# Ten-pass graph network: convolutions, a gate, edge attention and residual rounds

A Trainium2 kernel in raw Bass, and a series of changes to it. Each change is traced through the code, then its result is given.

The kernel runs ten passes over 102400 node rows, taken as `NG` = 100 groups of 1024 rows. On the fast path `steps` runs each engine's `fast` as a software pipeline, in which a stage at offset `off` handles group `n - off`. The `sync` engine loads and stores rows, `gpsimd` gathers neighbour rows into `ring`, `tensor` aggregates and multiplies, and `scalar` and `vector` evacuate, normalise and activate. After `CONV_RES` an edge loop takes 392 tiles of 128 edges in 98 rounds of 4 slots and scatter-adds exponential weights and messages into the tables of `payloads`, which `gpsimd` sums in `ATT_RES`. Semaphore counts order the engines: `after` for compute stages, `landed` for loads and stores, and `scattered[q]` for the scatter of each slot.

## The inputs

The reference program's inputs, by name, type and shape:

~~~text
x: float32 [100000, 64]
src: int32 [50000]
dst: int32 [50000]
L0_gnn_W1: float32 [64, 64]
L0_gnn_b1: float32 [64]
L0_gnn_W2: float32 [64, 64]
L0_gnn_b2: float32 [64]
L0_gnn_Wg: float32 [64, 128]
L0_gnn_bg: float32 [64]
L1_gnn_W1: float32 [64, 64]
L1_gnn_b1: float32 [64]
L1_gnn_W2: float32 [64, 64]
L1_gnn_b2: float32 [64]
L2_gnn_Wq: float32 [64, 64]
L2_gnn_Wk: float32 [64, 64]
L2_gnn_Wv: float32 [64, 64]
L3_gnn_W: float32 [64, 64]
L3_gnn_b: float32 [64]
L3_gnn_gamma: float32 [64]
L3_gnn_beta: float32 [64]
~~~

## The kernel

This version passes the check below. Parts that the changes do not touch are left out, as marked.

~~~python
from contextlib import ExitStack
import concourse.bass as bass
from concourse import mybir
ALU = mybir.AluOpType
ACT = mybir.ActivationFunctionType
AX_X = mybir.AxisListType.X
F32 = mybir.dt.float32
BF16 = mybir.dt.bfloat16
I32 = mybir.dt.int32
P = 128
D = 64
HEADS = 4
DH = D // HEADS
GB = 8
N_NODES = 100000
N_EDGES = 50000
NG = -(-N_NODES // (P * GB))
NG += -NG % 4
NROW = NG * P * GB
NBLK = NG * GB
U = 4
NT = -(-N_EDGES // P)
NT += -NT % U
NIT = NT // U
PAD_KEY = 1 << 20
PAY = D + HEADS
PT = 2
W2 = GB * D
HB = GB // 2
RB = 8
AHEAD = 3
BACK = 3
TP = NT // 4
S4 = 4
FULL = (NIT - AHEAD) // S4
(FIRST, CONV_A, CONV_GATE, CONV_B, CONV_RES, ATT_RES, ROUND_A, ROUND_B, ROUND_C, LAST) = range(10)
CONVS = (CONV_A, CONV_GATE, CONV_B, CONV_RES, ROUND_A, ROUND_B, ROUND_C, LAST)
ROUNDS = (ROUND_A, ROUND_B, ROUND_C, LAST)
READS_X = (FIRST, CONV_GATE, CONV_RES, ATT_RES, LAST)
WRITES_X = (CONV_GATE, CONV_RES, ATT_RES)
LN_RELU = (FIRST, CONV_GATE, CONV_RES, ATT_RES)
LINKS = {FIRST: 6, CONV_A: 2, CONV_GATE: 16, CONV_B: 2, CONV_RES: 9, ATT_RES: 9, ROUND_A: 10, ROUND_B: 10, ROUND_C: 10, LAST: 10}
def gnn_kernel(nc, x, src, dst, dst_row, src_row, wt, bias, out):
    with ExitStack() as ctx:
        def sb(name, shape, dt=F32):
            return ctx.enter_context(nc.sbuf_tensor(name, shape, dt))
        def ps(name, shape, dt=F32):
            return ctx.enter_context(nc.psum_tensor(name, shape, dt))
        def sem(name):
            return ctx.enter_context(nc.semaphore(name))
        table = [nc.dram_tensor(f"table{k}", [NROW, D], F32).ap() for k in range(10)]
        total = [nc.dram_tensor(f"total{k}", [NROW + P, D], F32).ap() for k in range(10)]
        sel_d = nc.dram_tensor("sel_d", [NG, P, 2 * GB * P], BF16).ap()
        payloads = [nc.dram_tensor(f"payload{q}", [NROW + P, PAY], F32).ap() for q in range(PT)]
        payload = payloads[0]
        xres = [nc.dram_tensor(f"xres{k}", [NROW, D], F32).ap() for k in range(3)]
        key = {"src": sb("src_key", [P, NT], I32), "dst": sb("dst_key", [P, NT], I32)}
# ... lines 58 to 91 left out
        rstd = sb("rstd", [P, S4, GB])
        rden = sb("rden", [P, S4, GB, HEADS])
        sel = sb("sel", [P, S4, 2 * GB, P], BF16)
        pay_more = sel[:].rearrange("p a k n -> p (a k n)").bitcast(F32)[:, 0:(PT - 1) * 2 * GB * PAY].rearrange("p (j u c) -> p j u c", j=PT - 1, u=2)
        idx_f = sb("idx_f", [P, S4, U], I32)
        ring = sb("ring", [P, RB * U + 1, D])
        sel32 = sb("sel32", [P, 2, 2 * GB, P])
# ... lines 99 to 144 left out
        hits2 = xnew[:].rearrange("p a c -> p (a c)")[:, 0:2 * NBLK]
        NAMES = ("row_in pchain c1 c2 oht_ready oht_used flag_ready fast_wt "
                 "f_idx f_sel f_agg f_add f_trans f_evac f_mm f_z f_sqin f_sq f_var f_std f_pre f_x f_out "
                 "f_cat f_gtr f_gev f_gmm f_gin f_gate chz chx chr chn chf sel_made go const_in iota mask prep oh_ready oh_used deg_done root_done norm_done zero_ready zero_out zero_pay f_pay "
                 "chain dchain sq_ready std_ready "
                 "trans_done aT_ready y_ready y_used cat_ready catT_psum catT_ready g_ready gate_ready "
                 "t_ready x_ready idx_ready "
# ... lines 152 to 169 left out
        def grp(tab, g, w=D):
            return tab[0:NROW, :].rearrange("(g p s) d -> g p (s d)", p=P, s=GB)[bass.ds(g, 1) if not isinstance(g, int) else slice(g, g + 1)].rearrange("g p c -> p (g c)")
        def col(t, g):
            return t[:, bass.ds(g * GB, GB)].unsqueeze(2).to_broadcast([P, GB, D])
        def b3(ap):
            return ap.rearrange("p (s d) -> p s d", s=GB)
        def spread(ap):
            return ap.unsqueeze(2).to_broadcast([P, GB, D])
        def vec(k):
            return bsb[:, k, :].unsqueeze(1).to_broadcast([P, GB, D])
        def before(k, kinds):
            return NG * sum(1 for j in range(k) if j in kinds)
        def n_loads(k):
            return (k in CONVS) + (k in READS_X) + (k == CONV_GATE) + (k == ATT_RES)
        def loads_before(k):
            return 16 * (NG // 2) * sum(n_loads(j) for j in range(k))
        def n_tstores(k):
            return 1 if k in (LAST, CONV_RES) else 2
        def tstores_before(k):
            return 16 * (NG // 2) * sum(n_tstores(j) for j in range(k))
        def xstores_before(k):
            return 16 * (NG // 2) * sum(1 for j in range(k) if j in WRITES_X)
        KINDS = {ev: CONVS for ev in "f_agg f_add f_trans f_evac f_mm f_sel f_idx".split()}
# ... lines 193 to 198 left out
        PER_BATCH = ("f_idx",)
        def upto(ev, k, m):
            return (NIT if ev in PER_BATCH else NG) * sum(1 for j in range(k) if j in KINDS[ev]) + m + 1
        def after(eng, ev, k, m, lag=0):
            if isinstance(m, int) and m < lag:
                return
            eng.wait_ge(s[ev], upto(ev, k, m - lag))
        def landed(eng, sems, kinds, k, m, u, turn, each=1, lag=0):
            if isinstance(m, int) and m < lag:
                return
            eng.wait_ge(sems[u], 16 * (each * (turn - lag // S4 + 1) + NG // S4 * sum(dmas(j, kinds) for j in range(k))))
        def raw_before(k, q):
            return sum(1 for j in range(k) if j in CONVS) * len(range(q, NIT, S4))
        def dmas(j, kinds):
            return kinds.get(j, 0)
        X_LOADS = {k: 1 + PT * (k == ATT_RES) for k in READS_X}
        T0_LOADS = {CONV_GATE: 1}
        OWN_LOADS = {k: 1 for k in CONVS}
        T_STORES = {k: 1 for k in range(10)}
        X_STORES = {k: 1 for k in WRITES_X}
        def x_part(k):
            return {CONV_GATE: 5, FIRST: 0, ATT_RES: 0}.get(k, 2)
        def steps(eng, k, body):
            lo = -(-(x_part(k) + 1 + S4) // S4)
            hi = FULL if k in CONVS else NG // S4 - 1
            for n in range(lo * S4):
                body(k, n, n % S4, n // S4)
            with eng.Fori(lo, hi) as it:
                for u in range(S4):
                    body(k, it * S4 + u, u, it)
            for n in range(hi * S4, NG + x_part(k) + 4):
                body(k, n, n % S4, n // S4)
        def at(n, u, it, off):
            m = n - off
            return (not isinstance(m, int)) or 0 <= m < NG, m, (u - off) % S4, it + (u - off) // S4
        ZERO_PAY = PT * (NG + 1)
        SCATTERS = 16 * NIT
        def links_before(k):
            return sum(NG * LINKS[j] for j in range(k))
        LEAD = 3
        def edge_steps(eng, body):
            def static(n):
                return lambda off: (0 <= n + off < NT, (n + off) // U, (n + off) % U)
            def dynamic(t, q):
                return lambda off: (True, t + (q + off) // U, (q + off) % U)
            for n in range(-IDX_LEAD, U):
                body(static(n))
            with eng.Fori(1, NIT - 1) as t:
                for q in range(U):
                    body(dynamic(t, q))
            for n in range(NT - U, NT + 2):
                body(static(n))
        IDX_LEAD = LEAD
        def slot_scattered(eng, q, t, a=0):
            if not (isinstance(t, int) and t == 0 and a == 0):
                eng.wait_ge(scattered[q], SCATTERS * a + 16 * t)
        BIAS = {CONV_A: 0, CONV_GATE: 1, CONV_B: 2, CONV_RES: 3, ROUND_A: 4, ROUND_B: 4, ROUND_C: 4, LAST: 4}
        B_GATE, B_GAMMA, B_BETA = 5, 6, 7
        pG = pB[1]
        def y_bank(k, q):
            return pB[0] if k == CONV_GATE else pB[q % 2]
        @block.sync
        def _(sp):
            n = 0
            for t, a in ((key["src"], src), (key["dst"], dst)):
                sp.dma_start(t[:], a).then_inc(s["const_in"], 16)
            sp.wait_ge(s["zero_ready"], 1)
            for k in range(4):
                for h in range(2):
                    sp.dma_start(wsb[h * D:(h + 1) * D, k, h * D:(h + 1) * D], wt[k * D:(k + 1) * D, :]).then_inc(s["const_in"], 16)
            for h in range(2):
                sp.dma_start(wround[h * D:(h + 1) * D, h * D:(h + 1) * D], wt[4 * D:5 * D, :]).then_inc(s["const_in"], 16)
# ... lines 271 to 277 left out
            def load(k, g, u, base):
# ... lines 279 to 283 left out
                if k in READS_X:
                    a = x if k in (FIRST, CONV_GATE) else xres[WRITES_X.index(k) - 1 if k != LAST else 2]
                    sp.dma_start(xt[:, u, :], grp(a, g)).then_inc(loaded[u], 16)
                if k == CONV_GATE:
                    sp.dma_start(t0[:, u, :], grp(table[FIRST], g)).then_inc(loaded[u], 16)
                if k == ATT_RES:
                    sp.dma_start(pay_in[:, u, :], grp(payload, g)).then_inc(loaded[u], 16)
            def store(k, g, u, base):
                if k in WRITES_X:
# ... lines 293 to 295 left out
                if k == LAST:
                    sp.dma_start(grp(out, g), tnew[:, u, :]).then_inc(stored_t[u], 16)
                else:
                    sp.dma_start(grp(table[k], g), tnew[:, u, :]).then_inc(stored_t[u], 16)
                    if n_tstores(k) == 2:
                        sp.dma_start(grp(total[k], g), tnew[:, u, :]).then_inc(stored_t[u], 16)
            def edge_rows(k, t, a):
                rows = src_row if k == CONV_RES else dst_row
                for q in range(U):
                    sp.wait_ge(s["idx_ready"], NT * a + t * U + q + 1)
                    sp.dma_start(krow[:, q, :], rows[bass.ds(t * U + q, 1), :].rearrange("a e -> (a e)").partition_broadcast(P)).then_inc(krow_in[q], 16)
            sp.dma_start(rowlay, dst_row.rearrange("(c p) e -> p c e", p=TP)).then_inc(s["row_in"], 16)
            for j in range(2):
                for h in range(2):
                    sp.dma_start(wgp[h * D:(h + 1) * D, j, h * D:(h + 1) * D], wt[(5 + j) * D:(6 + j) * D, :]).then_inc(s["row_in"], 16)
            with sp.Fori(0, NG // 2) as h:
                for u in range(2):
                    sp.wait_ge(s["sel_made"], h * 2 + u + 1)
                    sp.dma_start(sel_d[bass.ds(h * 2 + u, 1)].rearrange("a p c -> p (a c)"), sel[:, u].rearrange("p k n -> p (k n)")).then_inc(sel_out[u], 16)
            for u in range(2):
                sp.wait_ge(sel_out[u], 16 * (NG // 2))
            def fast_loads(k, n, u, it):
                if k in CONVS:
                    live, m, q, turn = at(n, u, it, -2)
                    if live:
                        after(sp, "f_sel", k, m, S4)
                        sp.dma_start(sel[:, q].rearrange("p k n -> p (k n)"), sel_d[m:m + 1].rearrange("a p c -> p (a c)") if isinstance(m, int) else sel_d[bass.ds(m, 1)].rearrange("a p c -> p (a c)")).then_inc(sel_in[q], 16)
                        after(sp, "f_add", k, m, S4)
                        sp.dma_start(own[:, q, :], grp(table[k - 1], m)).then_inc(own_in[q], 16)
                if k == CONV_GATE:
                    live, m, q, turn = at(n, u, it, -1)
                    if live:
                        after(sp, "f_cat", k, m, S4)
                        sp.dma_start(t0[:, q, :], grp(table[FIRST], m)).then_inc(t0_in[q], 16)
                if k in READS_X:
                    live, m, q, turn = at(n, u, it, x_part(k) - 2 - (k in CONVS))
                    if live:
                        after(sp, "f_out" if k == LAST else "f_x" if k in WRITES_X else "f_sqin", k, m, S4)
                        a = x if k in (FIRST, CONV_GATE) else xres[WRITES_X.index(k) - 1 if k != LAST else 2]
                        sp.dma_start(xt[:, q, :], grp(a, m)).then_inc(x_in[q], 16)
                        if k == ATT_RES:
                            sp.dma_start(pay_in[:, q, :], grp(payload, m)).then_inc(x_in[q], 16)
                            after(sp, "f_pay", k, m, 2)
                            for j in range(1, PT):
                                sp.dma_start(pay_more[:, j - 1, q % 2, :], grp(payloads[j], m)).then_inc(x_in[q], 16)
            def fast(k, n, u, it):
                fast_loads(k, n, u, it)
                live, m, q, turn = at(n, u, it, x_part(k) + 3)
                if live:
                    if k in WRITES_X:
                        after(sp, "f_x", k, m)
                        sp.dma_start(grp(xres[WRITES_X.index(k)], m), xnew[:, q, :]).then_inc(st_x[q], 16)
                    after(sp, "f_out", k, m)
                    sp.dma_start(grp(out if k == LAST else table[k], m), tnew[:, q, :]).then_inc(st_t[q], 16)
            def pass_stored(eng, sems, kinds, k):
                for q in range(S4):
                    eng.wait_ge(sems[q], 16 * (NG // S4) * sum(dmas(j, kinds) for j in range(k + 1)))
            sp.wait_ge(s["flag_ready"], 1)
            even = sp.value_load(flag[0:1, 0:1], min_val=0, max_val=1)
            with sp.If(even == 1):
                for k in range(10):
                    for n in (-2, -1):
                        fast_loads(k, n, n, 0)
                    steps(sp, k, fast)
                    pass_stored(sp, st_t, T_STORES, k)
                    if k in WRITES_X:
                        pass_stored(sp, st_x, X_STORES, k)
                    if k == CONV_RES:
                        with sp.Fori(0, NIT) as t:
                            edge_rows(k, t, 0)
                        for q in range(U):
                            sp.wait_ge(scattered[q], SCATTERS)
            with sp.Else():
              for k in range(10):
# ... lines 370 to 377 left out
                  if k != LAST:
                      with sp.Fori(0, NIT) as t:
                          edge_rows(k, t, k)
                      if k == CONV_RES:
                          sp.wait_ge(s["zero_pay"], 16 * ZERO_PAY)
                      for q in range(U):
                          sp.wait_ge(scattered[q], SCATTERS * (k + 1))
                      if k in WRITES_X:
                          for u in range(2):
# ... lines 387 to 390 left out
        def _(pool):
            nc.gpsimd.iota(bits[:, 0, :].rearrange("p c -> p c")[:, 0:1], [[0, 1]], base=NROW, channel_multiplier=1).then_inc(s["iota"], 1)
            nc.gpsimd.iota(iota_b[:], [[1, NBLK]], base=0, channel_multiplier=0, allow_small_or_imprecise_dtypes=True).then_inc(s["iota"], 1)
            nc.gpsimd.memset(ident[:], 0.0).then_inc(s["mask"], 1)
            nc.gpsimd.memset(lower[:], 1.0).then_inc(s["mask"], 1)
            pool.wait_ge(s["mask"], 2)
            nc.gpsimd.affine_select(out=ident[:], in_=ident[:], compare_op=ALU.not_equal, fill=1.0, base=0,
                                    pattern=[[-1, P]], channel_multiplier=1).then_inc(s["mask"], 1)
            nc.gpsimd.affine_select(out=lower[:], in_=lower[:], compare_op=ALU.is_gt, fill=0.0, base=0,
                                    pattern=[[-1, P]], channel_multiplier=1).then_inc(s["mask"], 1)
            def gather(k, a, n, q, t):
                pool.wait_ge(s["idx_ready"], NT * a + U * t + q + 1 + U)
                pool.wait_ge(s["sum_done"], NT * a + U * t + q + 1)
                pool.sem_inc(s["go"], 1)
                if k == CONV_RES:
                    pool.indirect_dma_start(msg[:, q, 0:D], None, table[k], bass.IndirectOffsetOnAxis(ap=idx_g[:, q, 0:1], axis=0)).then_inc(gathered[q], 16)
                    pool.indirect_dma_start(msg[:, q, D:2 * D], None, table[k], bass.IndirectOffsetOnAxis(ap=idx_g[:, q, 1:2], axis=0)).then_inc(gathered[q], 16)
                else:
                    pool.indirect_dma_start(msg[:, q, 0:D], None, table[k], bass.IndirectOffsetOnAxis(ap=idx_g[:, q, 0:1], axis=0)).then_inc(gathered[q], 16)
            def scatter(k, a, q, t, apart=False):
                pool.wait_ge(s["sum_used"], NT * a + U * t + q + 1 + U)
                if apart:
                    if q >= PT:
                        pool.wait_ge(scattered[q - PT], 16 * (t + 1))
                    else:
                        slot_scattered(pool, q - PT + U, t)
                elif q:
                    pool.wait_ge(scattered[q - 1], SCATTERS * a + 16 * t + 16)
                else:
                    pool.wait_ge(scattered[U - 1], SCATTERS * a + 16 * t)
                w = PAY if k == CONV_RES else D
                pool.sem_inc(s["go"], 1)
                pool.indirect_dma_start(payloads[q % PT if apart else 0] if k == CONV_RES else total[k], bass.IndirectOffsetOnAxis(ap=idx_s[:, q:q + 1], axis=0),
                                        summed[:, q, 0:w], None, compute_op=ALU.add).then_inc(scattered[q], 16)
            nc.gpsimd.iota(tiles_p[:], [[TP, 4]], base=0, channel_multiplier=1, allow_small_or_imprecise_dtypes=True).then_inc(s["iota"], 1)
            nc.gpsimd.iota(base_of[:], [[P, NBLK]], base=0, channel_multiplier=0, allow_small_or_imprecise_dtypes=True).then_inc(s["iota"], 1)
            nc.gpsimd.iota(tile0[:], [[U, NG], [0, GB]], base=0, channel_multiplier=0, allow_small_or_imprecise_dtypes=True).then_inc(s["iota"], 1)
            nc.gpsimd.memset(ones[:], 1.0).then_inc(s["iota"], 1)
            def edge_pass(k, a):
                for q in range(LEAD):
# ... lines 431 to 439 left out
            def fast_gather(k, b, slot):
# ... lines 441 to 444 left out
                pool.sem_inc(s["go"], 1)
                nc.gpsimd.tensor_copy(idx_f[:, q, :], row["src"][:, bass.ds(b * U, U)]).then_inc(s["f_idx"], 1)
                after(pool, "f_idx", k, b)
                pool.sem_inc(s["go"], 1)
                for j in range(U):
                    pool.indirect_dma_start(ring[:, slot * U + j, :], None, table[k - 1], bass.IndirectOffsetOnAxis(ap=idx_f[:, q, j:j + 1], axis=0)).then_inc(raw_in[q], 16)
            def add_payloads(k, m, q, turn):
                landed(pool, x_in, X_LOADS, k, m, q, turn, each=X_LOADS[k])
                pool.sem_inc(s["go"], 1)
                ins = nc.gpsimd.tensor_tensor(pay_in[:, q, :], pay_in[:, q, :], pay_more[:, 0, q % 2, :], ALU.add)
                ins.then_inc(s["f_pay"], 1)
            def fast_edge(tile):
                live, t, q = tile(LEAD)
                if live:
                    gather(CONV_RES, 0, None, q, t)
                live, t, q = tile(-1)
                if live:
                    scatter(CONV_RES, 0, q, t, apart=True)
            pool.wait_ge(s["zero_out"], 16 * 10)
            pool.wait_ge(s["flag_ready"], 1)
            even = pool.value_load(flag[0:1, 0:1], min_val=0, max_val=1)
            with pool.If(even == 1):
                for k in range(10):
                    if k in CONVS:
                        for q in range(S4):
                            pool.wait_ge(st_t[q], 16 * (NG // S4) * k)
                        for b in range(RB):
                            fast_gather(k, b, b)
# ... lines 473 to 477 left out
                    if k == CONV_RES:
                        for q in range(S4):
                            pool.wait_ge(st_t[q], 16 * (NG // S4) * (k + 1))
                        pool.wait_ge(s["zero_pay"], 16 * ZERO_PAY)
                        edge_steps(pool, fast_edge)
                    if k == ATT_RES:
# ... lines 484 to 494 left out
        def _(act):
# ... lines 496 to 504 left out
            def step(k, h, u):
# ... lines 506 to 518 left out
                if k in LN_RELU or k in ROUNDS:
                    c = before(k, LN_RELU + ROUNDS)
                    act.wait_ge(s["sq_ready"], 2 * (c + n) + 1)
                    nc.scalar.activation(sq[:, u, :], xc[:, u, :], ACT.Square).then_inc(s["std_ready"], 1)
                    act.wait_ge(s["sq_ready"], 2 * (c + n) + 2)
                    nc.scalar.activation(std[:, u, :], var[:, u, :], ACT.Sqrt).then_inc(s["std_ready"], 1)
            def edge_q(t, q):
                m = U * t + q
                act.wait_ge(s["hT_done"], m + 1)
                act.wait_ge(s["qkv_done"], m + 1)
                nc.scalar.copy(msgT[:, q, :], pB[q % 2][:, 0:P]).then_inc(s["hT_ready"], 1)
                act.wait_ge(s["qkv_done"], m + 1 + U)
                nc.scalar.copy(qs[:, q, :], pC[q % 2][:, 0:D]).then_inc(s["q_ready"], 1)
            def edge_exp(t, q):
                act.wait_ge(s["att_ready"], U * t + q + 1)
                nc.scalar.activation(pay[:, q, D:PAY], attc[:, q, :], ACT.Exp).then_inc(s["exp_ready"], 1)
            def edge_sums(k, a, t, q):
                act.wait_ge(s["sum_done"], NT * a + U * t + q + 1 + U)
                slot_scattered(act, q, t, a)
                w = PAY if k == CONV_RES else D
                nc.scalar.copy(summed[:, q, 0:w], pA[q % 2][:, 0:w]).then_inc(s["sum_used"], 1)
            def edge(k, a, t):
                for q in range(U):
                    if k == CONV_RES:
                        edge_q(t, q)
                        edge_exp(t, q)
                    edge_sums(k, a, t, q)
            def fast_edge(tile):
                live, t, q = tile(1)
                if live:
                    edge_q(t, q)
                live, t, q = tile(0)
                if live:
                    edge_exp(t, q)
                live, t, q = tile(-1)
                if live:
                    edge_sums(CONV_RES, 0, t, q)
            def fast_select(k, n, u, it):
                live, m, q, turn = at(n, u, it, -1)
                if live and k in CONVS:
                    landed(act, sel_in, OWN_LOADS, k, m, q, turn)
                    after(act, "f_agg", k, m, 2)
                    nc.scalar.copy(sel32[:, q % 2].rearrange("p k n -> p (k n)"), sel[:, q].rearrange("p k n -> p (k n)")).then_inc(s["f_sel"], 1)
            def fast(k, n, u, it):
                fast_select(k, n, u, it)
                r = x_part(k) + 1
                live, m, q, turn = at(n, u, it, r)
                if live and k in LN_RELU + ROUNDS:
                    after(act, "f_var", k, m)
                    nc.scalar.activation(std[:, q, :], var[:, q, :], ACT.Sqrt).then_inc(s["f_std"], 1)
                live, m, q, turn = at(n, u, it, r + 1)
                if live and k in KINDS["f_pre"]:
                    after(act, "f_pre", k, m)
                    landed(act, st_t, T_STORES, k, m, q, turn, lag=S4)
                    for j in range(GB):
                        ins = nc.scalar.mul(tnew[:, q, j * D:(j + 1) * D], xc[:, q, j * D:(j + 1) * D], dinv[:, bass.ds(m * GB + j, 1)])
                    ins.then_inc(s["f_out"], 1)
                live, m, q, turn = at(n, u, it, 1)
                if live and k in CONVS:
                    after(act, "f_trans", k, m)
                    after(act, "f_mm", k, m, 2)
                    nc.scalar.copy(aT[:, q % 2, :], pA[q % 2][:]).then_inc(s["f_evac"], 1)
                if k == CONV_GATE:
                    live, m, q, turn = at(n, u, it, 3)
                    if live:
                        after(act, "f_gtr", k, m)
                        after(act, "f_gmm", k, m, 1)
                        nc.scalar.copy(hhT[:, 0:HB, :].rearrange("p a b -> p (a b)"), pD[0][:])
                        nc.scalar.copy(hhT[:, HB:GB, :].rearrange("p a b -> p (a b)"), pD[1][:]).then_inc(s["f_gev"], 1)
                    live, m, q, turn = at(n, u, it, 4)
                    if live:
                        after(act, "f_gin", k, m)
                        nc.scalar.activation(gate[:, q % 2, :], gate[:, q % 2, :], ACT.Sigmoid).then_inc(s["f_gate"], 1)
                live, m, q, turn = at(n, u, it, x_part(k))
                if live and k in LN_RELU + ROUNDS:
                    after(act, "f_z" if k in ROUNDS else "f_sqin", k, m)
                    after(act, "f_var", k, m, 2)
                    nc.scalar.activation(sq[:, q % 2, :], (z if k in ROUNDS else xc)[:, q, :], ACT.Square).then_inc(s["f_sq"], 1)
            act.sem_inc(s["sum_used"], U)
            act.wait_ge(s["flag_ready"], 1)
            even = act.value_load(flag[0:1, 0:1], min_val=0, max_val=1)
            with act.If(even == 1):
                for k in range(10):
                    if k in CONVS:
                        fast_select(k, -1, -1, 0)
                    steps(act, k, fast)
                    if k == CONV_RES:
                        edge_steps(act, fast_edge)
# ... lines 607 to 615 left out
        def _(dve):
            links = [0]
            def link(ins, name="dchain"):
                links[0] += 1
                ins.then_inc(s[name], 1)
                dve.wait_ge(s[name], links[0])
# ... lines 622 to 625 left out
            nc.vector.memset(ring[:], 0.0)
            nc.vector.memset(wsb[:], 0.0).then_inc(s["zero_ready"], 1)
            dve.wait_ge(s["iota"], 6)
            link(nc.vector.tensor_copy(spare[:], bits[:, 0, 0:1]))
            dve.wait_ge(s["const_in"], 16 * 17)
            for k in ("src", "dst"):
                link(nc.vector.tensor_copy(keyf[k][:], key[k][:]))
# ... lines 633 to 643 left out
            def onehots(t):
                for q in range(U):
                    n = t * U + q
                    dve.wait_ge(s["oh_used"], n + 1)
                    nc.vector.tensor_scalar(onehot_lo[:, q, :], iota_b[:, 0:P], lo[:, bass.ds(n, 1)], None, ALU.is_equal).then_inc(s["oh_ready"], 1)
                    nc.vector.tensor_scalar(onehot_hi[:, q, :], iota_b[:], hi[:, bass.ds(n, 1)], None, ALU.is_equal).then_inc(s["oh_ready"], 1)
# ... lines 650 to 726 left out
                def link(ins):
                    made[0] += 1
                    ins.then_inc(s["chain"], 1)
                    dve.wait_ge(s["chain"], base + made[0])
# ... lines 731 to 740 left out
                def out_free():
                    dve.wait_ge(stored_t[u], tstores_before(k) + 16 * n_tstores(k) * h)
                def x_free():
                    dve.wait_ge(stored_x[u], xstores_before(k) + 16 * h)
# ... lines 745 to 821 left out
            def target(a, t, q):
                slot_scattered(dve, q, t, a)
                nc.vector.tensor_scalar(idx_s[:, q:q + 1], pos[:, q:q + 1], spare[:, 0:1], None, ALU.add)
# ... lines 825 to 836 left out
            def edge(k, a, t):
                for q in range(U):
                    edge_index(k, a, t, q)
                    if k == CONV_RES:
                        edge_weights(t, q)
            def fast_edge(tile):
                live, t, q = tile(IDX_LEAD)
                if live:
                    edge_index(CONV_RES, 0, t, q, late=True)
                live, t, q = tile(0)
                if live:
                    target(0, t, q)
                    edge_weights(t, q)
            dve.sem_inc(s["idx_ready"], U)
            dve.sem_inc(s["t_ready"], 2)
            dve.wait_ge(s["mask"], 4)
            def linker(name, k, m, per):
                made = [0]
                start = CHAINS[name](k) + m * per
                def link(ins):
                    made[0] += 1
                    assert made[0] <= per
                    ins.then_inc(s[name], 1)
                    dve.wait_ge(s[name], start + made[0])
                return link
            Z_LINKS = {CONV_A: 2, CONV_B: 2, CONV_GATE: 3, CONV_RES: 2, ATT_RES: 3, ROUND_A: 1, ROUND_B: 1, ROUND_C: 1, LAST: 1}
            X_LINKS = {k: 3 if k == CONV_GATE else 2 for k in LN_RELU}
            N_LINKS = {k: 2 for k in LN_RELU} | {CONV_RES: 1} | {k: 3 for k in ROUNDS} | {LAST: 4}
            CHAINS = {"chz": lambda k: NG * sum(Z_LINKS.get(j, 0) for j in range(k)),
# ... lines 866 to 868 left out
            def fast(k, n, u, it):
# ... lines 870 to 879 left out
                    after(dve, "f_trans", k, m, 2)
                    landed(dve, own_in, OWN_LOADS, k, m, q, turn)
                    nc.vector.tensor_tensor(asum[:, q % 2, :], pC[q % 2][:], own[:, q, :], ALU.add).then_inc(s["f_add"], 1)
                live, m, q, turn = at(n, u, it, 2)
                if live and k in CONVS:
                    link = linker("chz", k, m, Z_LINKS[k])
                    zt = b3(z[:, q, :])
# ... lines 887 to 894 left out
                    if k in (CONV_A, CONV_B):
                        landed(dve, st_t, T_STORES, k, m, q, turn, lag=S4)
                        nc.vector.scalar_tensor_tensor(b3(tnew[:, q, :]), zt, 0.0, col(dinv, m), ALU.max, ALU.mult).then_inc(s["f_out"], 1)
                    if k == CONV_GATE:
                        landed(dve, t0_in, T0_LOADS, k, m, q, turn)
                        after(dve, "f_gtr", k, m, S4)
                        link(nc.vector.tensor_tensor(b3(h0[:, q, :]), b3(t0[:, q, :]), col(root, m), ALU.mult))
                        nc.vector.scalar_tensor_tensor(hh[:, q, :], z[:, q, :], 0.0, h0[:, q, :], ALU.max, ALU.add).then_inc(s["f_cat"], 1)
                if k == CONV_GATE:
                    live, m, q, turn = at(n, u, it, 4)
                    if live:
                        after(dve, "f_gmm", k, m)
                        nc.vector.tensor_tensor(b3(gate[:, q % 2, :]), b3(pG[:]), vec(B_GATE), ALU.add).then_inc(s["f_gin"], 1)
                live, m, q, turn = at(n, u, it, x_part(k))
                if live and k in LN_RELU:
# ... lines 910 to 913 left out
                    if k == CONV_GATE:
                        after(dve, "f_gate", k, m)
                        link(nc.vector.tensor_tensor(hh[:, q, :], hh[:, q, :], gate[:, q % 2, :], ALU.mult))
                        nc.vector.tensor_tensor(xnew[:, q, :], hh[:, q, :], xt[:, q, :], ALU.add).then_inc(s["f_x"], 1)
                    if k == CONV_RES:
                        nc.vector.scalar_tensor_tensor(xnew[:, q, :], z[:, q, :], 0.0, xt[:, q, :], ALU.max, ALU.add).then_inc(s["f_x"], 1)
                    if k == ATT_RES:
                        lz = linker("chz", k, m, Z_LINKS[k])
# ... lines 922 to 928 left out
                        lz(ins)
                        nc.vector.tensor_tensor(xnew[:, q, :], z[:, q, :], xt[:, q, :], ALU.add).then_inc(s["f_x"], 1)
                    if k in WRITES_X:
                        after(dve, "f_x", k, m)
                    xn = b3((xt if k == FIRST else xnew)[:, q, :])
                    link(nc.vector.tensor_reduce(mean[:, q, :], xn, AX_X, ALU.add))
                    link(nc.vector.tensor_scalar(mean[:, q, :], mean[:, q, :], 1.0 / D, None, ALU.mult))
                    after(dve, "f_out", k, m, S4)
                    nc.vector.tensor_tensor(b3(xc[:, q, :]), xn, spread(mean[:, q, :]), ALU.subtract).then_inc(s["f_sqin"], 1)
                live, m, q, turn = at(n, u, it, x_part(k) + 1)
                if live and k in LN_RELU + ROUNDS:
                    link = linker("chn", k, m, N_LINKS[k])
                    r = rstd[:, q, :]
                    after(dve, "f_std", k, m)
                    link(nc.vector.reciprocal(r, std[:, q, :]))
                    if k in LN_RELU:
                        if k != CONV_RES:
                            link(nc.vector.tensor_tensor(r, r, dinv[:, bass.ds(m * GB, GB)], ALU.mult))
                        landed(dve, st_t, T_STORES, k, m, q, turn, lag=S4)
                        nc.vector.scalar_tensor_tensor(b3(tnew[:, q, :]), b3(xc[:, q, :]), 0.0, spread(r), ALU.max, ALU.mult).then_inc(s["f_out"], 1)
                    else:
                        if k != LAST:
                            after(dve, "f_out", k, m, S4)
                        link(nc.vector.tensor_tensor(b3(xc[:, q, :]), b3(z[:, q, :]), spread(r), ALU.mult))
                        link(nc.vector.tensor_tensor(b3(xc[:, q, :]), b3(xc[:, q, :]), vec(B_GAMMA), ALU.mult))
                        ins = nc.vector.tensor_tensor(b3(xc[:, q, :]), b3(xc[:, q, :]), vec(B_BETA), ALU.add)
                        if k == LAST:
                            link(ins)
                            landed(dve, x_in, X_LOADS, k, m, q, turn)
                            landed(dve, st_t, T_STORES, k, m, q, turn, lag=S4)
                            nc.vector.tensor_tensor(tnew[:, q, :], xc[:, q, :], xt[:, q, :], ALU.add).then_inc(s["f_out"], 1)
                        else:
                            ins.then_inc(s["f_pre"], 1)
            dve.wait_ge(s["flag_ready"], 1)
            even = dve.value_load(flag[0:1, 0:1], min_val=0, max_val=1)
            with dve.If(even == 1):
# ... lines 965 to 977 left out
        def _(pe):
# ... lines 979 to 984 left out
            def count(t, start=False, stop=False):
                for q in range(U):
                    n = t * U + q
                    pe.wait_ge(s["oh_ready"], 2 * n + 2)
                    for hf in range(2):
                        ins = nc.tensor.matmul(pA[hf][:, 0:NBLK // 2], onehot_lo[:, q, :], onehot_hi[:, q, hf * NBLK // 2:(hf + 1) * NBLK // 2],
                                               start=start and q == 0, stop=stop and q == U - 1, skip_group_check=True)
                    ins.then_inc(s["oh_used"], 1)
                if stop:
                    pe.wait_ge(s["oh_used"], NT + U)
                    pe.sem_inc(s["deg_done"], 1)
            count(0, start=True)
# ... lines 997 to 1025 left out
            def edge_products(a, t, q):
                m = U * t + q
                nc.tensor.transpose(pB[q % 2][:, 0:P], msg[:, q, :], ident[:]).then_inc(s["hT_done"], 1)
                pe.wait_ge(s["hT_ready"], m + 1)
                nc.tensor.matmul(pC[q % 2][:, 0:3 * D], msgT[:, q, :], wqkv[:], start=True, stop=True).then_inc(s["qkv_done"], 1)
            def edge_sum(k, a, t, q):
                m = U * t + q
                if k == CONV_RES:
                    pe.wait_ge(s["pay_ready"], m + 1)
                w = PAY if k == CONV_RES else D
                pe.wait_ge(s["sum_used"], NT * a + m + U - 1)
                nc.tensor.matmul(pA[q % 2][:, 0:w], eq[:, q, :], pay[:, q, :] if k == CONV_RES else msg[:, q, 0:D],
                                 start=True, stop=True).then_inc(s["sum_done"], 1)
# ... lines 1039 to 1047 left out
            def fast_edge(tile):
                live, t, q = tile(1)
                if live:
                    pe.wait_ge(gathered[q], 32 * (t + 1))
                    edge_products(0, t, q)
                live, t, q = tile(0)
                if live:
                    edge_sum(CONV_RES, 0, t, q)
# ... lines 1056 to 1070 left out
            Y_USED = {CONV_A: "f_out", CONV_B: "f_out", CONV_GATE: "f_cat", CONV_RES: "f_x"} | {k: "f_z" for k in ROUNDS}
            columns = ring[:].rearrange("p t c -> p (t c)")
            def fast(k, n, u, it):
                live, m, q, turn = at(n, u, it, 0)
                if live and k in CONVS:
                    pe.load(spots, place[0:1, bass.ds(m, 1), :])
                    spot = [pe.snap(r, min_val=0, max_val=(RB * U - 1) * D) for r in spots]
                    if not isinstance(m, int):
                        pe.wait_ge(raw_in[(u + AHEAD) % S4], 16 * U * (it + (u + AHEAD) // S4 + 1 + raw_before(k, (u + AHEAD) % S4)))
                    else:
                        for b in range(0 if m == 0 else m + AHEAD, min(m + AHEAD + 1, NIT)):
                            pe.wait_ge(raw_in[b % S4], 16 * U * (b // S4 + 1 + raw_before(k, b % S4)))
                    after(pe, "f_sel", k, m)
                    after(pe, "f_add", k, m, 2)
                    for j in range(GB):
                        width = P if j < GB - 1 else D
                        for e in range(2):
                            ins = nc.tensor.matmul(pC[q % 2][:, j * D:j * D + width], sel32[:, q % 2, 2 * j + e, :],
                                                   columns[:, bass.ds(spot[2 * j + e], width)],
                                                   start=e == 0, stop=e == 1, skip_group_check=True)
                    ins.then_inc(s["f_agg"], 1)
                live, m, q, turn = at(n, u, it, 1)
                if live and k in CONVS:
                    after(pe, "f_add", k, m)
                    after(pe, "f_evac", k, m, 2)
                    for j in range(HB):
                        ins = nc.tensor.transpose(pA[q % 2][:, j * P:(j + 1) * P], asum[:, q % 2, j * P:(j + 1) * P], ident[:])
                    ins.then_inc(s["f_trans"], 1)
                live, m, q, turn = at(n, u, it, 2)
                if live and k in CONVS:
                    after(pe, "f_evac", k, m)
                    after(pe, Y_USED[k], k, m, 1 if k == CONV_GATE else 2)
                    y = y_bank(k, q)
                    w = wcent[:] if k in ROUNDS else wsb[:, BIAS[k], :]
                    for j in range(HB):
                        ins = nc.tensor.matmul(y[:, j * P:(j + 1) * P], aT[:, q % 2, j * P:(j + 1) * P], w, start=True, stop=True)
                    ins.then_inc(s["f_mm"], 1)
                if k == CONV_GATE:
                    live, m, q, turn = at(n, u, it, 3)
                    if live:
                        after(pe, "f_cat", k, m)
                        after(pe, "f_gev", k, m, 1)
                        for j in range(HB):
                            nc.tensor.transpose(pD[0][:, j * P:(j + 1) * P], hh[:, q, j * P:(j + 1) * P], ident[:])
                        for j in range(HB):
                            ins = nc.tensor.transpose(pD[1][:, j * P:(j + 1) * P], h0[:, q, j * P:(j + 1) * P], ident[:])
                        ins.then_inc(s["f_gtr"], 1)
                    live, m, q, turn = at(n, u, it, 4)
                    if live:
                        after(pe, "f_gev", k, m)
                        after(pe, "f_gin", k, m, 1)
                        for j in range(HB):
                            for part in range(2):
                                ins = nc.tensor.matmul(pG[:, j * P:(j + 1) * P], hhT[:, part * HB + j, :], wgp[:, part, :],
                                                       start=part == 0, stop=part == 1)
                        ins.then_inc(s["f_gmm"], 1)
# ... lines 1127 to 1145 left out
def kernel(**inputs):
# ... lines 1147 to 1167 left out
    args = [nc.dram_tensor(f"in_{n}", v.shape, _mybir.dt.from_np(v.dtype), kind="ExternalInput").ap() for n, v in arrays.items()]
    out = nc.dram_tensor("out_dram", (NROW, D), F32, kind="ExternalOutput").ap()
# ... lines 1170 to 1174 left out
~~~

## The check

Each version is built for the chip and then run in the instruction-level simulator with its race detector on. The run must end, and the outputs must be finite and agree with the reference within bounds. A version can fail by a data race (a PSUM bank conflict among them), a semaphore race, a deadlock, NaN or inf, wrong values, a read of memory that it has not written, or a refusal by the build. The simulator fills memory that was never written with NaN and refuses most reads of bytes that still belong to an earlier tile.

## Change 1, to the kernel above

~~~diff
--- before.py
+++ after.py
@@ -410,10 +410,7 @@
             def scatter(k, a, q, t, apart=False):
                 pool.wait_ge(s["sum_used"], NT * a + U * t + q + 1 + U)
                 if apart:
-                    if q >= PT:
-                        pool.wait_ge(scattered[q - PT], 16 * (t + 1))
-                    else:
-                        slot_scattered(pool, q - PT + U, t)
+                    slot_scattered(pool, q, t, a)
                 elif q:
                     pool.wait_ge(scattered[q - 1], SCATTERS * a + 16 * t + 16)
                 else:
~~~

With `apart` set, `scatter` now waits through `slot_scattered` for its own slot's previous scatter, instead of for the scatter `PT` slots earlier. Two things are to be checked: whether two accumulating DMAs into the same `payloads[q % PT]` are never in flight together, and whether `summed[:, q]` and `idx_s[:, q]` stay unchanged until the scatter that reads them has landed.

Slots 1 and 3 both address `payloads[q % PT if apart else 0]`, which is `payloads[1]`, with `compute_op=ALU.add`. In round `t` slot 1's scatter raises `scattered[1]` to 16 * (t + 1). Slot 3's scatter comes two tiles later, and `slot_scattered(pool, q, t, a)` asks only for `scattered[3]` at 16 * t, its own scatter of the round before. Its `sum_used` wait counts copies into `summed`. Of `scattered[1]` only 16 * t is known, from slot 1's own wait, so both DMAs can be in flight on one table.

The Trainium skill, "DMA: Bandwidth & Descriptors", states that nothing orders DMAs across the 16 engines and that an accumulate loses a write landing between its read and its write. Slots 0 and 2 stand alike in `payloads[0]`.

`summed[:, q]` is written in `edge_sums` after `slot_scattered(act, q, t, a)`, and `idx_s[:, q:q + 1]` in `target` after `slot_scattered(dve, q, t, a)`. Both wait for all 16 increments of the slot's last scatter, so the sources stay put. The shared table is the race.

Verdict: it fails with a data race.

Result: the version failed with a data race.

~~~text
RaceCondition: Single-core race (core 0)
READ(payload1) without proper synchronization with prior op WRITE(payload1) that updates scattered1 to 64, but this READ only waited on scattered1 >= 48. Both are SDMA packets (numbered per (queue, engine) ring, over the whole run, in the order their producers registered them): prior is packet #1617 on SWDGE queue 0 (qPoolDynamic) engine 7; current is packet #1623 on SWDGE queue 0 (qPoolDynamic) engine 4: different SDMA engines of one queue, and nothing but a waited semaphore orders packets across engines. Remedy: wait the earlier DMA's semaphore before issuing the later one, or keep every pac [cut]
[cut]
~~~

## Change 2, to the kernel above

~~~diff
--- before.py
+++ after.py
@@ -24,7 +24,6 @@
 NIT = NT // U
 PAD_KEY = 1 << 20
 PAY = D + HEADS
-PT = 2
 W2 = GB * D
 HB = GB // 2
 RB = 8
@@ -51,7 +50,7 @@
         table = [nc.dram_tensor(f"table{k}", [NROW, D], F32).ap() for k in range(10)]
         total = [nc.dram_tensor(f"total{k}", [NROW + P, D], F32).ap() for k in range(10)]
         sel_d = nc.dram_tensor("sel_d", [NG, P, 2 * GB * P], BF16).ap()
-        payloads = [nc.dram_tensor(f"payload{q}", [NROW + P, PAY], F32).ap() for q in range(PT)]
+        payloads = [nc.dram_tensor(f"payload{q}", [NROW + P, PAY], F32).ap() for q in range(U)]
         payload = payloads[0]
         xres = [nc.dram_tensor(f"xres{k}", [NROW, D], F32).ap() for k in range(3)]
         key = {"src": sb("src_key", [P, NT], I32), "dst": sb("dst_key", [P, NT], I32)}
@@ -92,7 +91,7 @@
         rstd = sb("rstd", [P, S4, GB])
         rden = sb("rden", [P, S4, GB, HEADS])
         sel = sb("sel", [P, S4, 2 * GB, P], BF16)
-        pay_more = sel[:].rearrange("p a k n -> p (a k n)").bitcast(F32)[:, 0:(PT - 1) * 2 * GB * PAY].rearrange("p (j u c) -> p j u c", j=PT - 1, u=2)
+        pay_more = sel[:].rearrange("p a k n -> p (a k n)").bitcast(F32)[:, 0:(U - 1) * 2 * GB * PAY].rearrange("p (j u c) -> p j u c", j=U - 1, u=2)
         idx_f = sb("idx_f", [P, S4, U], I32)
         ring = sb("ring", [P, RB * U + 1, D])
         sel32 = sb("sel32", [P, 2, 2 * GB, P])
@@ -145,7 +144,7 @@
         hits2 = xnew[:].rearrange("p a c -> p (a c)")[:, 0:2 * NBLK]
         NAMES = ("row_in pchain c1 c2 oht_ready oht_used flag_ready fast_wt "
                  "f_idx f_sel f_agg f_add f_trans f_evac f_mm f_z f_sqin f_sq f_var f_std f_pre f_x f_out "
-                 "f_cat f_gtr f_gev f_gmm f_gin f_gate chz chx chr chn chf sel_made go const_in iota mask prep oh_ready oh_used deg_done root_done norm_done zero_ready zero_out zero_pay f_pay "
+                 "f_cat f_gtr f_gev f_gmm f_gin f_gate chz chx chr chn chf sel_made go const_in iota mask prep oh_ready oh_used deg_done root_done norm_done zero_ready zero_out zero_pay f_pay chp "
                  "chain dchain sq_ready std_ready "
                  "trans_done aT_ready y_ready y_used cat_ready catT_psum catT_ready g_ready gate_ready "
                  "t_ready x_ready idx_ready "
@@ -211,7 +210,7 @@
             return sum(1 for j in range(k) if j in CONVS) * len(range(q, NIT, S4))
         def dmas(j, kinds):
             return kinds.get(j, 0)
-        X_LOADS = {k: 1 + PT * (k == ATT_RES) for k in READS_X}
+        X_LOADS = {k: 1 + U * (k == ATT_RES) for k in READS_X}
         T0_LOADS = {CONV_GATE: 1}
         OWN_LOADS = {k: 1 for k in CONVS}
         T_STORES = {k: 1 for k in range(10)}
@@ -231,7 +230,7 @@
         def at(n, u, it, off):
             m = n - off
             return (not isinstance(m, int)) or 0 <= m < NG, m, (u - off) % S4, it + (u - off) // S4
-        ZERO_PAY = PT * (NG + 1)
+        ZERO_PAY = U * (NG + 1)
         SCATTERS = 16 * NIT
         def links_before(k):
             return sum(NG * LINKS[j] for j in range(k))
@@ -336,7 +335,7 @@
                         if k == ATT_RES:
                             sp.dma_start(pay_in[:, q, :], grp(payload, m)).then_inc(x_in[q], 16)
                             after(sp, "f_pay", k, m, 2)
-                            for j in range(1, PT):
+                            for j in range(1, U):
                                 sp.dma_start(pay_more[:, j - 1, q % 2, :], grp(payloads[j], m)).then_inc(x_in[q], 16)
             def fast(k, n, u, it):
                 fast_loads(k, n, u, it)
@@ -410,17 +409,14 @@
             def scatter(k, a, q, t, apart=False):
                 pool.wait_ge(s["sum_used"], NT * a + U * t + q + 1 + U)
                 if apart:
-                    if q >= PT:
-                        pool.wait_ge(scattered[q - PT], 16 * (t + 1))
-                    else:
-                        slot_scattered(pool, q - PT + U, t)
+                    slot_scattered(pool, q, t, a)
                 elif q:
                     pool.wait_ge(scattered[q - 1], SCATTERS * a + 16 * t + 16)
                 else:
                     pool.wait_ge(scattered[U - 1], SCATTERS * a + 16 * t)
                 w = PAY if k == CONV_RES else D
                 pool.sem_inc(s["go"], 1)
-                pool.indirect_dma_start(payloads[q % PT if apart else 0] if k == CONV_RES else total[k], bass.IndirectOffsetOnAxis(ap=idx_s[:, q:q + 1], axis=0),
+                pool.indirect_dma_start(payloads[q if apart else 0] if k == CONV_RES else total[k], bass.IndirectOffsetOnAxis(ap=idx_s[:, q:q + 1], axis=0),
                                         summed[:, q, 0:w], None, compute_op=ALU.add).then_inc(scattered[q], 16)
             nc.gpsimd.iota(tiles_p[:], [[TP, 4]], base=0, channel_multiplier=1, allow_small_or_imprecise_dtypes=True).then_inc(s["iota"], 1)
             nc.gpsimd.iota(base_of[:], [[P, NBLK]], base=0, channel_multiplier=0, allow_small_or_imprecise_dtypes=True).then_inc(s["iota"], 1)
@@ -451,7 +447,12 @@
             def add_payloads(k, m, q, turn):
                 landed(pool, x_in, X_LOADS, k, m, q, turn, each=X_LOADS[k])
                 pool.sem_inc(s["go"], 1)
-                ins = nc.gpsimd.tensor_tensor(pay_in[:, q, :], pay_in[:, q, :], pay_more[:, 0, q % 2, :], ALU.add)
+                for j in range(U - 1):
+                    ins = nc.gpsimd.tensor_tensor(pay_in[:, q, :], pay_in[:, q, :], pay_more[:, j, q % 2, :], ALU.add)
+                    if j < U - 2:
+                        ins.then_inc(s["chp"], 1)
+                        pool.wait_ge(s["chp"], m * (U - 2) + j + 1)
+                        pool.sem_inc(s["go"], 1)
                 ins.then_inc(s["f_pay"], 1)
             def fast_edge(tile):
                 live, t, q = tile(LEAD)
~~~

The change gives each of the `U` slots its own payload table, makes an `apart` `scatter` wait for its own slot's last scatter, and sums the tables in a chain counted by `chp`. Two things are to be checked: whether all `U` tables are zeroed, with `zero_pay` reaching `16 * ZERO_PAY`, and whether each add in `add_payloads` waits for the previous one through a `chp` value matching its group.

`payloads` now lists `U` = 4 tables of `NROW + P` rows, 101 pieces each. In the kernel above two listed tables account for 202 zeroing DMAs, 101 a table. The zeroing lines are unchanged and cannot name the deleted `PT`, so they go by the list: four tables account for 404, and `U * (NG + 1)` is 404. `gpsimd` waits for that before `edge_steps(pool, fast_edge)`. In that loop only slot `q` scatters into `payloads[q]`, and `slot_scattered(pool, q, t, a)` holds its scatter until `scattered[q]` is 16 * t, so accumulates into one table never overlap. `sync` waits for `SCATTERS` on every slot before the loads of `ATT_RES`.

`add_payloads` makes `U - 1` = 3 adds a group. The first two raise `chp`, so group `m` starts from 2 * m, and `m * (U - 2) + j + 1` gives 2m + 1 and 2m + 2, exactly the add just issued. The third add raises `f_pay`.

Its `landed` wait on `x_in` covers five loads, `xt`, `pay_in` and three of `pay_more`, and `X_LOADS` is `1 + U` = 5. `pay_more` takes 3 * 2 * 8 * 68 = 3264 of the 4096 float32 words in `sel`, and `after(sp, "f_pay", k, m, 2)` guards its two buffers. All four partial sums are added in order.

Verdict: it passes the check.

Result: the version passed the check.

## Change 3, on top of change 2

~~~diff
--- before.py
+++ after.py
@@ -219,13 +219,13 @@
             return {CONV_GATE: 5, FIRST: 0, ATT_RES: 0}.get(k, 2)
         def steps(eng, k, body):
             lo = -(-(x_part(k) + 1 + S4) // S4)
-            hi = FULL if k in CONVS else NG // S4 - 1
+            hi = FULL if k in CONVS else NG // S4
             for n in range(lo * S4):
                 body(k, n, n % S4, n // S4)
             with eng.Fori(lo, hi) as it:
                 for u in range(S4):
                     body(k, it * S4 + u, u, it)
-            for n in range(hi * S4, NG + x_part(k) + 4):
+            for n in range(hi * S4, NG + x_part(k) + 3):
                 body(k, n, n % S4, n // S4)
         def at(n, u, it, off):
             m = n - off
@@ -313,21 +313,21 @@
                     sp.dma_start(sel_d[bass.ds(h * 2 + u, 1)].rearrange("a p c -> p (a c)"), sel[:, u].rearrange("p k n -> p (k n)")).then_inc(sel_out[u], 16)
             for u in range(2):
                 sp.wait_ge(sel_out[u], 16 * (NG // 2))
-            def fast_loads(k, n, u, it):
+            def fast(k, n, u, it):
                 if k in CONVS:
-                    live, m, q, turn = at(n, u, it, -2)
+                    live, m, q, turn = at(n, u, it, 0)
                     if live:
                         after(sp, "f_sel", k, m, S4)
                         sp.dma_start(sel[:, q].rearrange("p k n -> p (k n)"), sel_d[m:m + 1].rearrange("a p c -> p (a c)") if isinstance(m, int) else sel_d[bass.ds(m, 1)].rearrange("a p c -> p (a c)")).then_inc(sel_in[q], 16)
                         after(sp, "f_add", k, m, S4)
                         sp.dma_start(own[:, q, :], grp(table[k - 1], m)).then_inc(own_in[q], 16)
                 if k == CONV_GATE:
-                    live, m, q, turn = at(n, u, it, -1)
+                    live, m, q, turn = at(n, u, it, 0)
                     if live:
                         after(sp, "f_cat", k, m, S4)
                         sp.dma_start(t0[:, q, :], grp(table[FIRST], m)).then_inc(t0_in[q], 16)
                 if k in READS_X:
-                    live, m, q, turn = at(n, u, it, x_part(k) - 2 - (k in CONVS))
+                    live, m, q, turn = at(n, u, it, max(0, x_part(k) - 2))
                     if live:
                         after(sp, "f_out" if k == LAST else "f_x" if k in WRITES_X else "f_sqin", k, m, S4)
                         a = x if k in (FIRST, CONV_GATE) else xres[WRITES_X.index(k) - 1 if k != LAST else 2]
@@ -337,9 +337,7 @@
                             after(sp, "f_pay", k, m, 2)
                             for j in range(1, U):
                                 sp.dma_start(pay_more[:, j - 1, q % 2, :], grp(payloads[j], m)).then_inc(x_in[q], 16)
-            def fast(k, n, u, it):
-                fast_loads(k, n, u, it)
-                live, m, q, turn = at(n, u, it, x_part(k) + 3)
+                live, m, q, turn = at(n, u, it, x_part(k) + 2)
                 if live:
                     if k in WRITES_X:
                         after(sp, "f_x", k, m)
@@ -353,8 +351,6 @@
             even = sp.value_load(flag[0:1, 0:1], min_val=0, max_val=1)
             with sp.If(even == 1):
                 for k in range(10):
-                    for n in (-2, -1):
-                        fast_loads(k, n, n, 0)
                     steps(sp, k, fast)
                     pass_stored(sp, st_t, T_STORES, k)
                     if k in WRITES_X:
@@ -555,30 +551,23 @@
                 if live:
                     edge_sums(CONV_RES, 0, t, q)
             def fast_select(k, n, u, it):
-                live, m, q, turn = at(n, u, it, -1)
+                live, m, q, turn = at(n, u, it, -2)
                 if live and k in CONVS:
                     landed(act, sel_in, OWN_LOADS, k, m, q, turn)
                     after(act, "f_agg", k, m, 2)
                     nc.scalar.copy(sel32[:, q % 2].rearrange("p k n -> p (k n)"), sel[:, q].rearrange("p k n -> p (k n)")).then_inc(s["f_sel"], 1)
             def fast(k, n, u, it):
-                fast_select(k, n, u, it)
                 r = x_part(k) + 1
                 live, m, q, turn = at(n, u, it, r)
                 if live and k in LN_RELU + ROUNDS:
                     after(act, "f_var", k, m)
                     nc.scalar.activation(std[:, q, :], var[:, q, :], ACT.Sqrt).then_inc(s["f_std"], 1)
-                live, m, q, turn = at(n, u, it, r + 1)
-                if live and k in KINDS["f_pre"]:
-                    after(act, "f_pre", k, m)
-                    landed(act, st_t, T_STORES, k, m, q, turn, lag=S4)
-                    for j in range(GB):
-                        ins = nc.scalar.mul(tnew[:, q, j * D:(j + 1) * D], xc[:, q, j * D:(j + 1) * D], dinv[:, bass.ds(m * GB + j, 1)])
-                    ins.then_inc(s["f_out"], 1)
                 live, m, q, turn = at(n, u, it, 1)
                 if live and k in CONVS:
                     after(act, "f_trans", k, m)
                     after(act, "f_mm", k, m, 2)
                     nc.scalar.copy(aT[:, q % 2, :], pA[q % 2][:]).then_inc(s["f_evac"], 1)
+                fast_select(k, n, u, it)
                 if k == CONV_GATE:
                     live, m, q, turn = at(n, u, it, 3)
                     if live:
@@ -595,13 +584,21 @@
                     after(act, "f_z" if k in ROUNDS else "f_sqin", k, m)
                     after(act, "f_var", k, m, 2)
                     nc.scalar.activation(sq[:, q % 2, :], (z if k in ROUNDS else xc)[:, q, :], ACT.Square).then_inc(s["f_sq"], 1)
+                live, m, q, turn = at(n, u, it, r)
+                if live and k in KINDS["f_pre"]:
+                    after(act, "f_pre", k, m)
+                    landed(act, st_t, T_STORES, k, m, q, turn, lag=S4)
+                    for j in range(GB):
+                        ins = nc.scalar.mul(tnew[:, q, j * D:(j + 1) * D], xc[:, q, j * D:(j + 1) * D], dinv[:, bass.ds(m * GB + j, 1)])
+                    ins.then_inc(s["f_out"], 1)
             act.sem_inc(s["sum_used"], U)
             act.wait_ge(s["flag_ready"], 1)
             even = act.value_load(flag[0:1, 0:1], min_val=0, max_val=1)
             with act.If(even == 1):
                 for k in range(10):
                     if k in CONVS:
-                        fast_select(k, -1, -1, 0)
+                        for n in (-2, -1):
+                            fast_select(k, n, n, 0)
                     steps(act, k, fast)
                     if k == CONV_RES:
                         edge_steps(act, fast_edge)
~~~

The change issues `sync`'s loads and stores at new offsets, shortens `steps`, runs `fast_select` two groups ahead, and moves the `f_pre` stage to the end of `act`'s `fast`. Two things are to be checked: whether `steps` still takes every group through every stage, and whether `sync` can issue the `sel` load `fast_select` awaits without needing an `f_out` that `act` raises only afterwards.

In the convolution passes `hi` stays `FULL` = 23, and the tail runs from n = 92 through `NG + x_part(k) + 2`. The largest offset is the store's `x_part(k) + 2`, which group 99 reaches at n = `NG + x_part(k) + 1`. `fast_select` at offset -2 gets groups 0 and 1 from the two steps ahead of `steps`. In the other passes `hi` = 25 ends the loop at n = 99, where the load at offset 0 takes group 99. Every group is served.

At step n `sync` loads `sel` for group n and then stores group `n - x_part(k) - 2`. In `ROUND_A` `x_part` is 2, so at n = 4 it loads group 4 and then waits for `f_out` of group 0. Group 5's load belongs to n = 5.

At n = 3 `act` runs `fast_select` for group 5 and waits on `sel_in[1]`. The `f_pre` stage, at `r` = 3, would raise `f_out` for group 0, but it now stands behind that call. `act` waits for group 5's load, `sync` stands before that load waiting for group 0's `f_out`, and `act` cannot reach it.

Verdict: it deadlocks.

Result: the version deadlocked.

~~~text
DeadlockException: Deadlock detected!
simulate(): machine quiescent with 7 timeline(s) still parked — deadlock:
  Core 0: ACT waits for SP, SP waits for ACT.
  The program has branches, so an instruction said to be still to come may never run.
  Core 0: ACT is stuck at I-9751 (EventSemaphore, just before kernel.py:558): sel_in1 (Sem189) is 1616 and must be >= 1632. SP I-1564 (DMACopy, kernel.py:321) would add 16, but comes 1 instruction after I-1562, where SP is stuck; 18 more instructions would add to it.
  Core 0: SP is stuck at I-1562 (DMACopy, kernel.py:346): f_out (Sem122) is 600 and must be >= 601. ACT I-9763 (Activation, kernel.py:592) would add 1, but comes 10 instructions after I-9751, where ACT is stuck; 79 more instructions would add to it.
[cut]
~~~

## Change 4, on top of change 2

~~~diff
--- before.py
+++ after.py
@@ -219,13 +219,13 @@
             return {CONV_GATE: 5, FIRST: 0, ATT_RES: 0}.get(k, 2)
         def steps(eng, k, body):
             lo = -(-(x_part(k) + 1 + S4) // S4)
-            hi = FULL if k in CONVS else NG // S4 - 1
+            hi = FULL if k in CONVS else NG // S4
             for n in range(lo * S4):
                 body(k, n, n % S4, n // S4)
             with eng.Fori(lo, hi) as it:
                 for u in range(S4):
                     body(k, it * S4 + u, u, it)
-            for n in range(hi * S4, NG + x_part(k) + 4):
+            for n in range(hi * S4, NG + x_part(k) + 3):
                 body(k, n, n % S4, n // S4)
         def at(n, u, it, off):
             m = n - off
@@ -313,21 +313,21 @@
                     sp.dma_start(sel_d[bass.ds(h * 2 + u, 1)].rearrange("a p c -> p (a c)"), sel[:, u].rearrange("p k n -> p (k n)")).then_inc(sel_out[u], 16)
             for u in range(2):
                 sp.wait_ge(sel_out[u], 16 * (NG // 2))
-            def fast_loads(k, n, u, it):
+            def fast(k, n, u, it):
                 if k in CONVS:
-                    live, m, q, turn = at(n, u, it, -2)
+                    live, m, q, turn = at(n, u, it, 0)
                     if live:
                         after(sp, "f_sel", k, m, S4)
                         sp.dma_start(sel[:, q].rearrange("p k n -> p (k n)"), sel_d[m:m + 1].rearrange("a p c -> p (a c)") if isinstance(m, int) else sel_d[bass.ds(m, 1)].rearrange("a p c -> p (a c)")).then_inc(sel_in[q], 16)
                         after(sp, "f_add", k, m, S4)
                         sp.dma_start(own[:, q, :], grp(table[k - 1], m)).then_inc(own_in[q], 16)
                 if k == CONV_GATE:
-                    live, m, q, turn = at(n, u, it, -1)
+                    live, m, q, turn = at(n, u, it, 0)
                     if live:
                         after(sp, "f_cat", k, m, S4)
                         sp.dma_start(t0[:, q, :], grp(table[FIRST], m)).then_inc(t0_in[q], 16)
                 if k in READS_X:
-                    live, m, q, turn = at(n, u, it, x_part(k) - 2 - (k in CONVS))
+                    live, m, q, turn = at(n, u, it, max(0, x_part(k) - 2))
                     if live:
                         after(sp, "f_out" if k == LAST else "f_x" if k in WRITES_X else "f_sqin", k, m, S4)
                         a = x if k in (FIRST, CONV_GATE) else xres[WRITES_X.index(k) - 1 if k != LAST else 2]
@@ -337,9 +337,7 @@
                             after(sp, "f_pay", k, m, 2)
                             for j in range(1, U):
                                 sp.dma_start(pay_more[:, j - 1, q % 2, :], grp(payloads[j], m)).then_inc(x_in[q], 16)
-            def fast(k, n, u, it):
-                fast_loads(k, n, u, it)
-                live, m, q, turn = at(n, u, it, x_part(k) + 3)
+                live, m, q, turn = at(n, u, it, x_part(k) + 2)
                 if live:
                     if k in WRITES_X:
                         after(sp, "f_x", k, m)
@@ -353,8 +351,6 @@
             even = sp.value_load(flag[0:1, 0:1], min_val=0, max_val=1)
             with sp.If(even == 1):
                 for k in range(10):
-                    for n in (-2, -1):
-                        fast_loads(k, n, n, 0)
                     steps(sp, k, fast)
                     pass_stored(sp, st_t, T_STORES, k)
                     if k in WRITES_X:
@@ -561,13 +557,24 @@
                     after(act, "f_agg", k, m, 2)
                     nc.scalar.copy(sel32[:, q % 2].rearrange("p k n -> p (k n)"), sel[:, q].rearrange("p k n -> p (k n)")).then_inc(s["f_sel"], 1)
             def fast(k, n, u, it):
-                fast_select(k, n, u, it)
                 r = x_part(k) + 1
                 live, m, q, turn = at(n, u, it, r)
                 if live and k in LN_RELU + ROUNDS:
                     after(act, "f_var", k, m)
                     nc.scalar.activation(std[:, q, :], var[:, q, :], ACT.Sqrt).then_inc(s["f_std"], 1)
-                live, m, q, turn = at(n, u, it, r + 1)
+                fast_select(k, n, u, it)
+                if k == CONV_GATE:
+                    live, m, q, turn = at(n, u, it, 3)
+                    if live:
+                        after(act, "f_gtr", k, m)
+                        after(act, "f_gmm", k, m, 1)
+                        nc.scalar.copy(hhT[:, 0:HB, :].rearrange("p a b -> p (a b)"), pD[0][:])
+                        nc.scalar.copy(hhT[:, HB:GB, :].rearrange("p a b -> p (a b)"), pD[1][:]).then_inc(s["f_gev"], 1)
+                    live, m, q, turn = at(n, u, it, 4)
+                    if live:
+                        after(act, "f_gin", k, m)
+                        nc.scalar.activation(gate[:, q % 2, :], gate[:, q % 2, :], ACT.Sigmoid).then_inc(s["f_gate"], 1)
+                live, m, q, turn = at(n, u, it, r)
                 if live and k in KINDS["f_pre"]:
                     after(act, "f_pre", k, m)
                     landed(act, st_t, T_STORES, k, m, q, turn, lag=S4)
~~~

The change moves `sync`'s loads and stores to new offsets, shortens `steps`, and in `act`'s `fast` places `fast_select` and a `CONV_GATE` block before an `f_pre` stage at offset `r`. Two things are to be checked: whether `act` raises `f_gev` and `f_gate` exactly once per group, and whether `sync` can issue each `sel` load without needing an `f_out` that `act` raises only afterwards.

The diff inserts a `CONV_GATE` block ahead of the `f_pre` stage, and the old block after the `f_evac` copy is still there. Each group thus raises `f_gev` and `f_gate` twice, while `upto` counts one a group. For group 0 at n = 3 both blocks write `hhT[:, 0:HB, :]`. Between them stand waits on `f_trans`, `f_mm` and again `f_gtr`, none of which follows from the first copy, and `after(act, "f_gmm", k, m, 1)` returns because `m < lag`. The second write of `hhT` is unordered against the first.

The harm goes further. The first `f_gev` lets `tensor` transpose group 1 into `pD` while the second copies read it, and the second `Sigmoid` acts on a finished gate. The gate stage has offset 4, so the `hhT` pair at n = 3 is met first.

At step n `act` selects group n + 1, and in `ROUND_A` it then raises `f_out` for group n - 3. `sync` waits for that `f_out` at step n + 1, after issuing the load of group n + 1, so no circle forms there. The duplicated block is the race.

Verdict: it fails with a data race.

Result: the version failed with a data race.

~~~text
RaceCondition: Single-core race (core 0)
WRITE(hhT) without proper synchronization with prior op WRITE(hhT) which is Activation instruction #814, but this WRITE is only synchronized with Activation instructions through #812.
Prior Instruction I-8651 : ACT TensorCopy wait:S[f_gtr]>=1 out=[dt.float32@hhT_set:[[1024, 128], [1, 512]]] in=[dt.float32@pD0_set:[[512, 128], [1, 512]]] 
Current Instruction I-8657 : ACT TensorCopy wait:S[f_gtr]>=1 out=[dt.float32@hhT_set:[[1024, 128], [1, 512]]] in=[dt.float32@pD0_set:[[512, 128], [1, 512]]] 
~~~
